# A change to a kernel

A Trainium2 kernel in Tile. Each change is traced through the code before it is run; then its result is given, and at the end why.

## The inputs

From the reference program:

~~~python
kernel_name = 'mk_seq_postln_d1_jaxref_r2_810fc7'
_drawn_inputs = setup_inputs
def setup_inputs(seed: int=0):
    np.random.seed(seed)
    _w = jnp.asarray
    def _L0_attn_setup():
        import jax, jax.numpy as jnp
        import numpy as np
        NUM_HEADS = 16
        key = jax.random.key(seed)
        kx, kq, kk, kv = jax.random.split(key, 4)
        N, S, D = (2, 2048, 512)
        scale = 1.0 / np.sqrt(D)
        x = jax.random.normal(kx, (N, S, D), dtype=jnp.float32)
        Wq = jax.random.normal(kq, (D, D), dtype=jnp.float32) * scale
        Wk = jax.random.normal(kk, (D, D), dtype=jnp.float32) * scale
        Wv = jax.random.normal(kv, (D, D), dtype=jnp.float32) * scale
        return {'x': x, 'Wq': Wq, 'Wk': Wk, 'Wv': Wv}
    _L0_attn_in = _L0_attn_setup()
    def _L0_ffn_setup():
        import jax, jax.numpy as jnp
        import numpy as np
        MAX_VAL = 100.0
        key = jax.random.key(seed)
        k1, k2, k3 = jax.random.split(key, 3)
        B, S, D_IN, D_OUT = (4, 4096, 512, 512)
        x = jax.random.normal(k1, (B, S, D_IN), dtype=jnp.float32)
        weights = jax.random.normal(k2, (D_OUT, D_IN), dtype=jnp.float32)
        scale = jnp.ones((D_OUT,), dtype=jnp.float32)
        bias = jax.random.normal(k3, (D_OUT,), dtype=jnp.float32)
        return {'x': x, 'weights': weights, 'scale': scale, 'bias': bias}
    _L0_ffn_in = _L0_ffn_setup()
    _d = {'L0_attn_x': _L0_attn_in['x'], 'L0_attn_Wq': _L0_attn_in['Wq'], 'L0_attn_Wk': _L0_attn_in['Wk'], 'L0_attn_Wv': _L0_attn_in['Wv'], 'L0_ffn_weights': _L0_ffn_in['weights'], 'L0_ffn_scale': _L0_ffn_in['scale'], 'L0_ffn_bias': _L0_ffn_in['bias']}
    _x0 = _d['L0_attn_x']
    _d['L0_attn_x'] = jax.random.normal(jax.random.fold_in(jax.random.key(seed), 1), (4, 2048, 512), dtype=_x0.dtype)
    del _x0
    return _d
def setup_inputs(seed=0):
    import zlib
    import numpy as np
    out = dict(_drawn_inputs(seed))
    spreads = {'L0_ffn_scale': (1.0, 0.2)}
    factors = {}
    for name, (base, spread) in spreads.items():
        noise = np.random.default_rng([zlib.crc32(name.encode()), seed]).standard_normal(out[name].shape)
        drawn = base * np.exp(spread * noise) if base else spread * noise
        out[name] = jnp.asarray(drawn.astype(out[name].dtype))
    for name, factor in factors.items():
        out[name] = (out[name] * factor).astype(out[name].dtype)
    return out
~~~

## The kernel

This version passes the check below.

~~~python
import math
from collections import defaultdict
from contextlib import ExitStack
import concourse.bass as bass
import concourse.tile as tile
from concourse import mybir
from concourse.bass import ds, ts
from concourse.masks import make_identity
from concourse._compat import with_exitstack
F32 = mybir.dt.float32
BF16 = mybir.dt.bfloat16
AF = mybir.ActivationFunctionType
ALU = mybir.AluOpType
AX = mybir.AxisListType
PSUM = bass.MemoryType.PSUM
@with_exitstack
def kernel_body(
    ctx: ExitStack,
    tc: tile.TileContext,
    x: bass.AP,
    wq: bass.AP,
    wk: bass.AP,
    wv: bass.AP,
    w_ffn: bass.AP,
    ffn_scale: bass.AP,
    ffn_bias: bass.AP,
    out: bass.AP,
):
    nc = tc.nc
    B, S, D = x.shape
    P = 128
    H = 16
    HD = D // H
    HG = 4
    NG = H // HG
    DC = D // P
    QB = 512
    NQB = S // QB
    NTQ = QB // P
    NT = S // P
    NKB = S // QB
    EPS = 1e-5
    MAX_VAL = 100.0
    SM_SCALE = 1.0 / math.sqrt(HD)
    STEPS = NQB * NT
    LEAD = NT + 2
    ctx.enter_context(tc.manual_schedule())
    const = ctx.enter_context(tc.tile_pool(name="const", bufs=1))
    xpool = ctx.enter_context(tc.tile_pool(name="xpool", bufs=NQB))
    stage = ctx.enter_context(tc.tile_pool(name="stage", bufs=4))
    xtpool = ctx.enter_context(tc.tile_pool(name="xtpool", bufs=NQB))
    kpool = ctx.enter_context(tc.tile_pool(name="kpool", bufs=2))
    qpool = ctx.enter_context(tc.tile_pool(name="qpool", bufs=3))
    vpool = ctx.enter_context(tc.tile_pool(name="vpool", bufs=2))
    ppool = ctx.enter_context(tc.tile_pool(name="ppool", bufs=3))
    apool = ctx.enter_context(tc.tile_pool(name="apool", bufs=2))
    work = ctx.enter_context(tc.tile_pool(name="work", bufs=2))
    once = ctx.enter_context(tc.tile_pool(name="once", bufs=1))
    small = ctx.enter_context(tc.tile_pool(name="small", bufs=2))
    psum = ctx.enter_context(tc.tile_pool(name="psum", bufs=1, space=PSUM))
    ps = psum.tile([P, 8, QB], F32, name="ps")
    SINGLE, SUMS = 6, 7
    free = list(range(7))
    def pairs(s):
        return [2 * ((s + i) % 3) for i in range(3)]
    def begin_step(s):
        X, Y, Z = pairs(s)
        free[:] = [Z, Z + 1, SINGLE, X, X + 1, Y, Y + 1]
    def bank(cols=QB):
        i = free.pop(0)
        free.append(i)
        return ps[:, i, :cols]
    def bank3(a, b):
        return bank(a * b).rearrange("p (a b) -> p a b", a=a)
    ident = const.tile([P, P], F32, name="ident")
    make_identity(nc, ident)
    ident_bf = const.tile([P, P], BF16, name="ident_bf")
    nc.vector.tensor_copy(ident_bf, ident)
    ones_bf = const.tile([P, P], BF16, name="ones_bf")
    nc.vector.memset(ones_bf, 1.0)
    ones = const.tile([P, HD], F32, name="ones")
    nc.vector.memset(ones, 1.0)
    power = const.tile([P, NTQ], F32, name="power")
    nc.vector.memset(power, -0.5)
    split = [const.tile([P, NTQ, HG, HD], BF16, name=f"split{i}") for i in range(2)]
    for t in split:
        nc.gpsimd.memset(t, 0.0)
    def load_weight(w, name):
        raw = xpool.tile([P, DC, D], F32, tag="xg", name=f"raw_{name}")
        nc.scalar.dma_start(out=raw, in_=w.rearrange("(c p) i -> p c i", p=P))
        return raw
    def transpose_weight(raw, name):
        wt = const.tile([P, DC, D], F32, name=f"{name}T")
        for ic in range(DC):
            pt = bank3(DC, P)
            for oc in range(DC):
                nc.tensor.transpose(pt[:, oc, :], raw[:, oc, ts(ic, P)], ident)
            nc.scalar.copy(wt[:, ic, :].rearrange("p (c o) -> p c o", c=DC), pt)
        return wt
    raws = {n: load_weight(w, n) for n, w in (("wk", wk), ("wq", wq), ("wv", wv), ("ws", w_ffn))}
    scale_t = const.tile([P, DC], F32, name="scale_t")
    nc.sync.dma_start(out=scale_t, in_=ffn_scale.rearrange("(c p) -> p c", p=P))
    bias_bc = const.tile([P, D], F32, name="bias_bc")
    nc.sync.dma_start(out=bias_bc, in_=ffn_bias.partition_broadcast(P))
    wkT = transpose_weight(raws["wk"], "wk")
    wqT = transpose_weight(raws["wq"], "wq")
    wvT = transpose_weight(raws["wv"], "wv")
    ws = raws["ws"]
    nc.vector.tensor_scalar(ws, ws, 0.0, 2.0, ALU.is_ge, ALU.mult)
    for oc in range(DC):
        nc.vector.tensor_scalar(
            ws[:, oc, :], ws[:, oc, :], 1.0, scale_t[:, oc : oc + 1], ALU.subtract, ALU.mult
        )
    wsT = transpose_weight(ws, "ws")
    xT = {}
    xg = {}
    kT = {}
    qT = {}
    vv = {}
    negm = {}
    parts = {}
    acc = {}
    outs = {}
    def transpose_x(b, g, j):
        if j == 0:
            xT[b, g] = xtpool.tile([P, DC, QB], F32, tag="xT", name=f"xT_{b}_{g}")
        xs = stage.tile([P, D], F32, tag="xs", name="xs")
        nc.sync.dma_start(out=xs, in_=x[b, ds(g * QB + j * P, P), :])
        pt = bank3(DC, P)
        for c in range(DC):
            nc.tensor.transpose(pt[:, c, :], xs[:, ts(c, P)], ident)
        nc.scalar.copy(xT[b, g][:, :, ts(j, P)], pt)
    def load_x(b, g):
        xg[b, g] = xpool.tile([P, NTQ, D], F32, tag="xg", name=f"x_{b}_{g}")
        nc.sync.dma_start(
            out=xg[b, g], in_=x[b, ds(g * QB, QB), :].rearrange("(j p) d -> p j d", p=P)
        )
    def piece(lhs, rhs, dst):
        pp = bank(P)
        for c in range(DC):
            nc.tensor.matmul(
                pp, lhsT=lhs(c), rhs=rhs(c), start=(c == 0), stop=(c == DC - 1)
            )
        nc.scalar.copy(dst, pp)
    def tokens(n, t):
        return lambda c: xT[n // NG, t // NTQ][:, c, ts(t % NTQ, P)]
    def weights(wT, n):
        return lambda c: wT[:, c, ts(n % NG, P)]
    def project_k(n, t):
        if n not in kT:
            kT[n] = kpool.tile([P, S], F32, tag="kT", name="kT")
        piece(weights(wkT, n), tokens(n, t), kT[n][:, ts(t, P)])
    def project_q(n, t):
        qb, j = divmod(t, NTQ)
        if (n, qb) not in qT:
            qT[n, qb] = qpool.tile([P, QB], F32, tag="qT", name="qT")
        piece(weights(wqT, n), tokens(n, t), qT[n, qb][:, ts(j, P)])
    def project_v(n, t):
        if n not in vv:
            vv[n] = vpool.tile([P, NT, P], F32, tag="vv", name="vv")
        piece(tokens(n, t), weights(wvT, n), vv[n][:, t, :])
    def max_unit(s, n, qb, u):
        qc, kb = divmod(u, NKB)
        if u == 0:
            parts[n, qb] = small.tile([P, NTQ, HG, NKB], F32, tag="part", name="part")
        part = parts[n, qb]
        banks = free[:HG]
        for h in range(HG):
            rows = slice(h * HD, (h + 1) * HD)
            nc.tensor.matmul(
                ps[:, banks[h], :], lhsT=qT[n, qb][rows, ts(qc, P)], rhs=kT[n][rows, ts(kb, QB)],
                start=True, stop=True,
            )
        X, Y, Z = pairs(s)
        left = [i for i in (Y, Y + 1, Z, Z + 1, X, X + 1, SINGLE) if i in banks]
        while left:
            i = left.pop(0)
            h, k = banks.index(i), 1
            if left and i % 2 == 0 and left[0] == i + 1 and banks[h + 1 : h + 2] == [i + 1]:
                left.pop(0)
                k = 2
            nc.vector.tensor_reduce(
                part[:, qc, h : h + k, kb], ps[:, i : i + k, :], AX.X, ALU.max, negate=True
            )
    def max_parts(n, qb):
        part = parts.pop((n, qb))
        nm = ps[:, SINGLE, : NTQ * HG].rearrange("p (q h) -> p q h", h=HG)
        sp = split[qb % 2]
        nc.vector.tensor_reduce(nm, part, AX.X, ALU.min)
        for t in range(3):
            nc.vector.tensor_copy(sp[:, :, :, t], nm)
            if t < 2:
                nc.vector.tensor_tensor(nm, nm, sp[:, :, :, t], ALU.subtract)
    def max_rows(n, qb):
        sp = split[qb % 2]
        pt = bank(QB // 2).bitcast(BF16)
        for qc in range(NTQ):
            nc.tensor.transpose(
                pt[:, ts(qc, P)], sp[:, qc, :, :].rearrange("p h d -> p (h d)"), ident_bf
            )
        negm[n, qb] = small.tile([P, QB], BF16, tag="negm", name="negm")
        nc.vector.tensor_copy(negm[n, qb], pt)
    def scores(s, n, qb, kc):
        X, Y, Z = pairs(s)
        banks = [ps[:, i, :] for i in (X, X + 1, Y, Y + 1)]
        for h in range(HG):
            rows = slice(h * HD, (h + 1) * HD)
            nc.tensor.matmul(
                banks[h], lhsT=ones_bf[rows, :], rhs=negm[n, qb][rows, :],
                start=True, stop=False,
            )
        for h in range(HG):
            rows = slice(h * HD, (h + 1) * HD)
            nc.tensor.matmul(
                banks[h], lhsT=kT[n][rows, ts(kc, P)], rhs=qT[n, qb][rows, :],
                start=False, stop=True,
            )
        p = ppool.tile([P, HG, QB], F32, tag="p", name="p")
        for h, i in ((0, X), (2, Y)):
            nc.scalar.activation(p[:, h : h + 2, :], ps[:, i : i + 2, :], AF.Exp, scale=SM_SCALE)
        return p
    def weighted(n, qb, kc, p, before):
        po = ps[:, SUMS, :]
        for h in range(HG):
            cols = slice(h * HD, (h + 1) * HD)
            nc.tensor.matmul(
                po[cols, :], lhsT=vv[n][:, kc, cols], rhs=p[:, h, :],
                start=(kc == 0), stop=(kc == NT - 1),
            )
        if kc == 1:
            acc[n, qb] = apool.tile([P, HG, QB], F32, tag="acc", name="acc")
        if kc > 0:
            a = acc[n, qb]
            nc.gpsimd.tensor_tensor(a, before if kc == 1 else a, p, ALU.add)
        if kc == NT - 1:
            oT = once.tile([P, QB], F32, tag="oT", name="oT")
            nc.scalar.copy(oT, po)
            outs[n, qb] = oT
    def denominators(n, qb):
        a = acc.pop((n, qb))
        pd = bank()
        for h in range(HG):
            nc.tensor.matmul(
                pd[h * HD : (h + 1) * HD, :], lhsT=ones, rhs=a[:, h, :],
                start=True, stop=True,
            )
        nc.vector.reciprocal(pd, pd)
        o = once.tile([P, QB], F32, tag="o", name="o")
        nc.vector.tensor_tensor(o, outs.pop((n, qb)), pd, ALU.mult)
        outs[n, qb] = o
    def add_attention(n, qb):
        b, g = divmod(n, NG)
        o = outs.pop((n, qb))
        pt = bank3(NTQ, P)
        for t in range(NTQ):
            nc.tensor.transpose(pt[:, t, :], o[:, ts(t, P)], ident)
        cols = xg[b, qb][:, :, ts(g, P)]
        nc.vector.tensor_tensor(cols, cols, pt, ALU.add)
    class Finish:
        def __init__(self, b, g):
            self.b, self.g = b, g
            self.mv, self.rs, self.nb, self.nT = {}, {}, {}, {}
        def row(self, j):
            return xg[self.b, self.g][:, j, :]
        def stats(self, i, j):
            if j == 0:
                self.mv[i] = small.tile([P, NTQ, 2], F32, tag=f"mv{i}", name="mv")
            st = small.tile([P, 6], F32, tag="st", name="st")
            nc.vector.bn_stats(st, self.row(j))
            nc.vector.bn_aggr(self.mv[i][:, j, :], st)
        def rstd(self, i):
            ve = small.tile([P, NTQ], F32, tag="ve", name="ve")
            nc.vector.tensor_scalar(ve, self.mv[i][:, :, 1], EPS, None, ALU.add)
            self.rs[i] = small.tile([P, NTQ], F32, tag=f"rs{i}", name="rs")
            nc.gpsimd.tensor_tensor(self.rs[i], ve, power, ALU.pow)
        def shift(self, i):
            self.nb[i] = small.tile([P, NTQ], F32, tag=f"nb{i}", name="nb")
            nc.vector.scalar_tensor_tensor(
                self.nb[i], self.mv[i][:, :, 0], -1.0, self.rs[i], ALU.mult, ALU.mult
            )
        def norm(self, i, j):
            nc.scalar.activation(
                self.row(j), self.row(j), AF.Identity,
                bias=self.nb[i][:, j : j + 1], scale=self.rs[i][:, j : j + 1],
            )
        def turn(self, j):
            pt = bank3(DC, P)
            for c in range(DC):
                nc.tensor.transpose(pt[:, c, :], self.row(j)[:, ts(c, P)], ident)
            self.nT[j] = work.tile([P, DC, P], F32, tag="nT", name="nT")
            nc.scalar.copy(self.nT[j], pt)
        def ffn(self, j, half):
            cols = ts(half, D // 2)
            py = bank(D // 2)
            for c in range(DC):
                nc.tensor.matmul(
                    py, lhsT=self.nT[j][:, c, :], rhs=wsT[:, c, cols],
                    start=(c == 0), stop=(c == DC - 1),
                )
            nc.vector.tensor_tensor(py, py, bias_bc[:, cols], ALU.add)
            nc.vector.tensor_scalar(py, py, MAX_VAL, -MAX_VAL, ALU.min, ALU.max)
            dst = self.row(j)[:, cols]
            nc.vector.tensor_tensor(dst, dst, py, ALU.add)
        def store(self):
            nc.sync.dma_start(
                out=out[self.b, ds(self.g * QB, QB), :].rearrange("(j p) d -> p j d", p=P),
                in_=xg[self.b, self.g],
            )
    N = B * NG
    total = N * STEPS
    beside, behind = defaultdict(list), defaultdict(list)
    load = defaultdict(float)
    def at(step, f, *args, cost=0.0):
        (beside if cost else behind)[step].append(lambda: f(*args))
        load[step] += cost
    def between(first, last, f, *args, cost):
        step = min(range(first, last + 1), key=lambda s: (load[s], s))
        at(step, f, *args, cost=cost)
    for n in range(N):
        b, g = divmod(n, NG)
        s0 = n * STEPS
        for qb in range(NQB):
            first = s0 + NT * qb
            at(first - 3, max_parts, n, qb)
            at(first - 1, max_rows, n, qb, cost=0.3)
            last = first + NT - 1
            at(last + 3, denominators, n, qb, cost=1.0)
            at(last + 4, add_attention, n, qb, cost=0.6)
            if g == NG - 1:
                f = Finish(b, qb)
                for j in range(NTQ):
                    at(last + 5 + j, f.stats, 1, j)
                at(last + 8, f.rstd, 1)
                at(last + 10, f.shift, 1)
                for j in range(NTQ):
                    at(last + 10 + 3 * j, f.norm, 1, j)
                    at(last + 12 + 3 * j, f.turn, j, cost=0.5)
                    at(last + 13 + 3 * j, f.ffn, j, 0, cost=1.7)
                    at(last + 14 + 3 * j, f.ffn, j, 1, cost=1.7)
                    at(last + 14 + 3 * j, f.stats, 2, j)
                at(last + 24, f.rstd, 2)
                at(last + 26, f.shift, 2)
                for j in range(NTQ):
                    at(last + 26 + j, f.norm, 2, j)
                at(last + 29, f.store)
    for n in range(N):
        b, g = divmod(n, NG)
        s0 = n * STEPS
        ready = [s0 - STEPS + 1] * NQB
        if g == 0:
            for i in range(NQB):
                at(s0 + 16 * i - 2, load_x, b, i)
                start = s0 - STEPS + (2, 10, 20, 31)[i]
                for j in range(NTQ):
                    at(start + j, transpose_x, b, i, j, cost=0.5)
                ready[i] = start + NTQ + 1
        for t in range(NT):
            between(ready[t // NTQ], s0 - LEAD - 1, project_k, n, t, cost=1.0)
        for t in range(NT):
            qb, j = divmod(t, NTQ)
            last = s0 + NT * qb - LEAD + NTQ * j - 1
            if g == NG - 1:
                last = min(last, s0 + (0, 9, 19, 30)[qb])
            between(max(s0 + NT * (qb - 2), s0 - 40), last, project_q, n, t, cost=1.0)
        for t in range(NT):
            between(max(s0 - 40, ready[t // NTQ]), s0 - 1, project_v, n, t, cost=1.0)
    held = before = None
    lo, hi = min(beside), max(max(beside), max(behind))
    for s in range(lo, hi + 1):
        now = None
        begin_step(s)
        if 0 <= s < total:
            n, at_n = divmod(s, STEPS)
            qb, kc = divmod(at_n, NT)
            now = (n, qb, kc, scores(s, n, qb, kc))
        for f in beside[s]:
            f()
        if 0 <= s + LEAD < total:
            n, at_n = divmod(s + LEAD, STEPS)
            max_unit(s, n, *divmod(at_n, NT))
        if held is not None:
            weighted(*held, before)
            before = held[3]
        held = now
        for f in behind[s]:
            f()
_INS = [
    "L0_attn_x",
    "L0_attn_Wq",
    "L0_attn_Wk",
    "L0_attn_Wv",
    "L0_ffn_weights",
    "L0_ffn_scale",
    "L0_ffn_bias",
]
_OUTS = [((4, 2048, 512), "float32")]
def kernel(**inputs):
    import numpy as _np
    import concourse.bacc as _bacc
    import concourse.tile as _tile
    from concourse import mybir as _mybir
    from concourse.bass_utils import run_bass_kernel_spmd as _run
    nc = _bacc.Bacc("TRN2", target_bir_lowering=False, num_devices=1)
    arrays, args = {}, []
    for name in _INS:
        a = _np.ascontiguousarray(inputs[name])
        arrays[f"in_{name}_dram"] = a
        args.append(nc.dram_tensor(f"in_{name}_dram", a.shape, _mybir.dt.from_np(a.dtype), kind="ExternalInput").ap())
    for i, (shape, dtype) in enumerate(_OUTS):
        dt = _mybir.dt.from_np(_np.dtype(dtype))
        args.append(nc.dram_tensor(f"out_{i}_dram", shape, dt, kind="ExternalOutput").ap())
    with _tile.TileContext(nc) as tc:
        kernel_body(tc, *args)
    r = _run(nc, [arrays], core_ids=[0])
    got = tuple(r.results[0][f"out_{i}_dram"] for i in range(len(_OUTS)))
    return got[0]
~~~

## The check

Each version is built for the chip and then run in the instruction-level simulator with its race detector on. The run must end, and the outputs must be finite and agree with the reference within bounds. A version can fail by a data race, a semaphore race, a deadlock, NaN or inf, wrong values, a read of memory that it has not written, or a refusal by the build. The simulator fills memory that was never written with NaN and refuses most reads of bytes that still belong to an earlier tile. Tile gives a tile its slot at its first write; tiles of one tag take their slots in the order in which the code first writes them, while other ready work may be reordered; a deadlock over slots is found when the kernel is built.

## Change 1, to the kernel above

~~~diff
--- before.py
+++ after.py
@@ -43,11 +43,14 @@
     MAX_VAL = 100.0
     SM_SCALE = 1.0 / math.sqrt(HD)
     STEPS = NQB * NT
+    THIRDS = (0, 172, 344, D)
     LEAD = NT + 2
     ctx.enter_context(tc.manual_schedule())
     const = ctx.enter_context(tc.tile_pool(name="const", bufs=1))
-    xpool = ctx.enter_context(tc.tile_pool(name="xpool", bufs=NQB))
+    xpool = ctx.enter_context(tc.tile_pool(name="xpool", bufs=2))
     stage = ctx.enter_context(tc.tile_pool(name="stage", bufs=4))
+    cpool = ctx.enter_context(tc.tile_pool(name="cpool", bufs=2))
+    dram = ctx.enter_context(tc.tile_pool(name="dram", bufs=1, space=bass.MemoryType.DRAM))
     xtpool = ctx.enter_context(tc.tile_pool(name="xtpool", bufs=NQB))
     kpool = ctx.enter_context(tc.tile_pool(name="kpool", bufs=2))
     qpool = ctx.enter_context(tc.tile_pool(name="qpool", bufs=3))
@@ -60,18 +63,24 @@
     psum = ctx.enter_context(tc.tile_pool(name="psum", bufs=1, space=PSUM))
     ps = psum.tile([P, 8, QB], F32, name="ps")
     SINGLE, SUMS = 6, 7
-    free = list(range(7))
+    used = []
+    order = list(range(7))
     def pairs(s):
         return [2 * ((s + i) % 3) for i in range(3)]
     def begin_step(s):
         X, Y, Z = pairs(s)
-        free[:] = [Z, Z + 1, SINGLE, X, X + 1, Y, Y + 1]
+        used.clear()
+        order[:] = [Z, Z + 1, SINGLE] + ([] if 0 <= s < total else [X, X + 1, Y, Y + 1])
     def bank(cols=QB):
-        i = free.pop(0)
-        free.append(i)
+        i = order[len(used) % len(order)]
+        used.append(i)
         return ps[:, i, :cols]
     def bank3(a, b):
         return bank(a * b).rearrange("p (a b) -> p a b", a=a)
+    def max_banks(s):
+        X, Y, Z = pairs(s)
+        fresh = [i for i in (Z, Z + 1, SINGLE) if i not in used]
+        return (fresh + [X, X + 1] + [i for i in (Z, Z + 1, SINGLE) if i in used])[:HG]
     ident = const.tile([P, P], F32, name="ident")
     make_identity(nc, ident)
     ident_bf = const.tile([P, P], BF16, name="ident_bf")
@@ -86,7 +95,10 @@
     for t in split:
         nc.gpsimd.memset(t, 0.0)
     def load_weight(w, name):
-        raw = xpool.tile([P, DC, D], F32, tag="xg", name=f"raw_{name}")
+        if name == "ws":
+            raw = xpool.tile([P, DC, D], F32, tag="xg", name="raw_ws")
+        else:
+            raw = ppool.tile([P, DC, D], F32, tag="p", name=f"raw_{name}")
         nc.scalar.dma_start(out=raw, in_=w.rearrange("(c p) i -> p c i", p=P))
         return raw
     def transpose_weight(raw, name):
@@ -113,7 +125,10 @@
         )
     wsT = transpose_weight(ws, "ws")
     xT = {}
+    xin = {}
+    res = {}
     xg = {}
+    xc = {}
     kT = {}
     qT = {}
     vv = {}
@@ -121,20 +136,22 @@
     parts = {}
     acc = {}
     outs = {}
+    rec = {}
+    coming = [(b, g, j) for b in range(B) for g in range(NQB) for j in range(NTQ)]
+    def load_x():
+        if coming:
+            b, g, j = coming.pop(0)
+            xin[b, g, j] = stage.tile([P, D], F32, tag="xs", name="xs")
+            nc.sync.dma_start(out=xin[b, g, j], in_=x[b, ds(g * QB + j * P, P), :])
     def transpose_x(b, g, j):
         if j == 0:
             xT[b, g] = xtpool.tile([P, DC, QB], F32, tag="xT", name=f"xT_{b}_{g}")
-        xs = stage.tile([P, D], F32, tag="xs", name="xs")
-        nc.sync.dma_start(out=xs, in_=x[b, ds(g * QB + j * P, P), :])
+        xs = xin.pop((b, g, j))
         pt = bank3(DC, P)
         for c in range(DC):
             nc.tensor.transpose(pt[:, c, :], xs[:, ts(c, P)], ident)
-        nc.scalar.copy(xT[b, g][:, :, ts(j, P)], pt)
-    def load_x(b, g):
-        xg[b, g] = xpool.tile([P, NTQ, D], F32, tag="xg", name=f"x_{b}_{g}")
-        nc.sync.dma_start(
-            out=xg[b, g], in_=x[b, ds(g * QB, QB), :].rearrange("(j p) d -> p j d", p=P)
-        )
+        nc.vector.tensor_copy(xT[b, g][:, :, ts(j, P)], pt)
+        load_x()
     def piece(lhs, rhs, dst):
         pp = bank(P)
         for c in range(DC):
@@ -164,7 +181,9 @@
         if u == 0:
             parts[n, qb] = small.tile([P, NTQ, HG, NKB], F32, tag="part", name="part")
         part = parts[n, qb]
-        banks = free[:HG]
+        banks = max_banks(s)
+        if n == qb == 0:
+            kb, qc = divmod(u, NTQ)
         for h in range(HG):
             rows = slice(h * HD, (h + 1) * HD)
             nc.tensor.matmul(
@@ -219,14 +238,14 @@
         for h, i in ((0, X), (2, Y)):
             nc.scalar.activation(p[:, h : h + 2, :], ps[:, i : i + 2, :], AF.Exp, scale=SM_SCALE)
         return p
-    def weighted(n, qb, kc, p, before):
-        po = ps[:, SUMS, :]
+    def weighted(n, qb, kc, p, some):
         for h in range(HG):
             cols = slice(h * HD, (h + 1) * HD)
             nc.tensor.matmul(
-                po[cols, :], lhsT=vv[n][:, kc, cols], rhs=p[:, h, :],
+                ps[cols, SUMS, some], lhsT=vv[n][:, kc, cols], rhs=p[:, h, some],
                 start=(kc == 0), stop=(kc == NT - 1),
             )
+    def add_up(n, qb, kc, p, before):
         if kc == 1:
             acc[n, qb] = apool.tile([P, HG, QB], F32, tag="acc", name="acc")
         if kc > 0:
@@ -234,7 +253,7 @@
             nc.gpsimd.tensor_tensor(a, before if kc == 1 else a, p, ALU.add)
         if kc == NT - 1:
             oT = once.tile([P, QB], F32, tag="oT", name="oT")
-            nc.scalar.copy(oT, po)
+            nc.scalar.copy(oT, ps[:, SUMS, :])
             outs[n, qb] = oT
     def denominators(n, qb):
         a = acc.pop((n, qb))
@@ -244,22 +263,47 @@
                 pd[h * HD : (h + 1) * HD, :], lhsT=ones, rhs=a[:, h, :],
                 start=True, stop=True,
             )
-        nc.vector.reciprocal(pd, pd)
-        o = once.tile([P, QB], F32, tag="o", name="o")
-        nc.vector.tensor_tensor(o, outs.pop((n, qb)), pd, ALU.mult)
-        outs[n, qb] = o
+        dT = once.tile([P, QB], F32, tag="dT", name="dT")
+        nc.vector.tensor_copy(dT, pd)
+        acc[n, qb] = dT
+    def turn_back(src):
+        pt = bank3(NTQ, P)
+        for t in range(NTQ):
+            nc.tensor.transpose(pt[:, t, :], src[:, ts(t, P)], ident)
+        return pt.rearrange("p t (h r) -> p t h r", h=HG)
+    def reciprocals(n, qb):
+        pd = turn_back(acc.pop((n, qb)))
+        rec[n, qb] = small.tile([P, NTQ, HG, 1], F32, tag="rec", name="rec")
+        nc.vector.reciprocal(rec[n, qb], pd[:, :, :, 0:1])
+    def load_columns(n, qb):
+        b, g = divmod(n, NG)
+        xc[n, qb] = cpool.tile([P, NTQ, P], F32, tag="xc", name="xc")
+        nc.sync.dma_start(
+            out=xc[n, qb],
+            in_=x[b, ds(qb * QB, QB), ts(g, P)].rearrange("(j p) d -> p j d", p=P),
+        )
     def add_attention(n, qb):
         b, g = divmod(n, NG)
-        o = outs.pop((n, qb))
-        pt = bank3(NTQ, P)
-        for t in range(NTQ):
-            nc.tensor.transpose(pt[:, t, :], o[:, ts(t, P)], ident)
-        cols = xg[b, qb][:, :, ts(g, P)]
-        nc.vector.tensor_tensor(cols, cols, pt, ALU.add)
+        pt = turn_back(outs.pop((n, qb)))
+        by = rec.pop((n, qb)).to_broadcast([P, NTQ, HG, HD])
+        nc.vector.tensor_tensor(pt, pt, by, ALU.mult)
+        cols = xc.pop((n, qb))
+        nc.vector.tensor_tensor(cols, cols, pt.rearrange("p t h r -> p t (h r)"), ALU.add)
+        if g == 0:
+            res[b, qb] = dram.tile([QB, D], F32, tag=f"res{qb}", name=f"res_{b}_{qb}", bufs=2)
+        nc.sync.dma_start(
+            out=res[b, qb][:, ts(g, P)].rearrange("(j p) d -> p j d", p=P), in_=cols
+        )
     class Finish:
         def __init__(self, b, g):
             self.b, self.g = b, g
             self.mv, self.rs, self.nb, self.nT = {}, {}, {}, {}
+        def load(self):
+            xg[self.b, self.g] = xpool.tile([P, NTQ, D], F32, tag="xg", name="xg")
+            nc.sync.dma_start(
+                out=xg[self.b, self.g],
+                in_=res.pop((self.b, self.g)).rearrange("(j p) d -> p j d", p=P),
+            )
         def row(self, j):
             return xg[self.b, self.g][:, j, :]
         def stats(self, i, j):
@@ -288,10 +332,10 @@
             for c in range(DC):
                 nc.tensor.transpose(pt[:, c, :], self.row(j)[:, ts(c, P)], ident)
             self.nT[j] = work.tile([P, DC, P], F32, tag="nT", name="nT")
-            nc.scalar.copy(self.nT[j], pt)
-        def ffn(self, j, half):
-            cols = ts(half, D // 2)
-            py = bank(D // 2)
+            nc.vector.tensor_copy(self.nT[j], pt)
+        def ffn(self, j, third):
+            cols = slice(THIRDS[third], THIRDS[third + 1])
+            py = bank(cols.stop - cols.start)
             for c in range(DC):
                 nc.tensor.matmul(
                     py, lhsT=self.nT[j][:, c, :], rhs=wsT[:, c, cols],
@@ -304,86 +348,124 @@
         def store(self):
             nc.sync.dma_start(
                 out=out[self.b, ds(self.g * QB, QB), :].rearrange("(j p) d -> p j d", p=P),
-                in_=xg[self.b, self.g],
+                in_=xg.pop((self.b, self.g)),
             )
     N = B * NG
     total = N * STEPS
-    beside, behind = defaultdict(list), defaultdict(list)
-    load = defaultdict(float)
-    def at(step, f, *args, cost=0.0):
-        (beside if cost else behind)[step].append(lambda: f(*args))
-        load[step] += cost
-    def between(first, last, f, *args, cost):
-        step = min(range(first, last + 1), key=lambda s: (load[s], s))
-        at(step, f, *args, cost=cost)
-    for n in range(N):
-        b, g = divmod(n, NG)
-        s0 = n * STEPS
-        for qb in range(NQB):
-            first = s0 + NT * qb
-            at(first - 3, max_parts, n, qb)
-            at(first - 1, max_rows, n, qb, cost=0.3)
-            last = first + NT - 1
-            at(last + 3, denominators, n, qb, cost=1.0)
-            at(last + 4, add_attention, n, qb, cost=0.6)
-            if g == NG - 1:
-                f = Finish(b, qb)
-                for j in range(NTQ):
-                    at(last + 5 + j, f.stats, 1, j)
-                at(last + 8, f.rstd, 1)
-                at(last + 10, f.shift, 1)
-                for j in range(NTQ):
-                    at(last + 10 + 3 * j, f.norm, 1, j)
-                    at(last + 12 + 3 * j, f.turn, j, cost=0.5)
-                    at(last + 13 + 3 * j, f.ffn, j, 0, cost=1.7)
-                    at(last + 14 + 3 * j, f.ffn, j, 1, cost=1.7)
-                    at(last + 14 + 3 * j, f.stats, 2, j)
-                at(last + 24, f.rstd, 2)
-                at(last + 26, f.shift, 2)
-                for j in range(NTQ):
-                    at(last + 26 + j, f.norm, 2, j)
-                at(last + 29, f.store)
+    behind = defaultdict(list)
+    tasks = {"small": [], "big": []}
+    done = {}
+    def at(step, f, *args):
+        behind[step].append(lambda: f(*args))
+    def task(kind, first, last, f, *args, after=None, gap=1):
+        tasks[kind].append((last, first, len(tasks[kind]), f, args, after, gap))
+        return kind, len(tasks[kind]) - 1
+    def finish(b, qb, a, every):
+        f = Finish(b, qb)
+        at(a, f.load)
+        for j in range(NTQ):
+            at(a + 3 + j // 2, f.stats, 1, j)
+        at(a + 4, f.rstd, 1)
+        at(a + 6, f.shift, 1)
+        for j in range(NTQ):
+            t = a + 7 + every * j
+            at(t, f.norm, 1, j)
+            turned = task("small", t + 1, t + 3, f.turn, j)
+            for k in range(3):
+                task("big", t + 2, t + max(every, 6), f.ffn, j, k, after=turned)
+            at(t + max(every, 6), f.stats, 2, j)
+        e = a + 7 + every * (NTQ - 1) + max(every, 6)
+        at(e, f.rstd, 2)
+        at(e + 2, f.shift, 2)
+        for j in range(NTQ):
+            at(e + 2 + j // 2, f.norm, 2, j)
+        at(e + 3, f.store)
+    turned = {}
+    start = -LEAD - 9
     for n in range(N):
         b, g = divmod(n, NG)
         s0 = n * STEPS
         ready = [s0 - STEPS + 1] * NQB
-        if g == 0:
-            for i in range(NQB):
-                at(s0 + 16 * i - 2, load_x, b, i)
-                start = s0 - STEPS + (2, 10, 20, 31)[i]
-                for j in range(NTQ):
-                    at(start + j, transpose_x, b, i, j, cost=0.5)
-                ready[i] = start + NTQ + 1
+        for i in range(NQB):
+            if g:
+                break
+            first = start if n == 0 else s0 - STEPS + (2, 10, 20, 31)[i]
+            last = -LEAD + NTQ * i - 2 if n == 0 else first + 2 * NTQ
+            for j in range(NTQ):
+                turned[b, i, j] = task("small", first, last, transpose_x, b, i, j)
+            ready[i] = first
         for t in range(NT):
-            between(ready[t // NTQ], s0 - LEAD - 1, project_k, n, t, cost=1.0)
-        for t in range(NT):
-            qb, j = divmod(t, NTQ)
-            last = s0 + NT * qb - LEAD + NTQ * j - 1
+            i, j = divmod(t, NTQ)
+            free = s0 - STEPS + 1 if n else start
+            task("big", max(free, ready[i]), s0 - LEAD - 1 + i * (1 if n else NTQ),
+                 project_k, n, t, after=turned[b, i, j])
+            last = s0 + NT * i - LEAD + NTQ * j - 1
+            if n == 0 and i == 0:
+                last = -LEAD - 1
             if g == NG - 1:
-                last = min(last, s0 + (0, 9, 19, 30)[qb])
-            between(max(s0 + NT * (qb - 2), s0 - 40), last, project_q, n, t, cost=1.0)
-        for t in range(NT):
-            between(max(s0 - 40, ready[t // NTQ]), s0 - 1, project_v, n, t, cost=1.0)
+                last = min(last, s0 + (0, 9, 19, 30)[i])
+            task("big", max(s0 + NT * (i - 2), start), last, project_q, n, t,
+                 after=turned[b, i, j])
+            task("big", max(s0 - STEPS + 2, ready[i], start), s0 + t if n == 0 else s0 - 1,
+                 project_v, n, t, after=turned[b, i, j])
+        for qb in range(NQB):
+            first = s0 + NT * qb
+            last = first + NT - 1
+            at(first - 3, max_parts, n, qb)
+            task("small", first - 1, first - 1, max_rows, n, qb)
+            at(last + 2, load_columns, n, qb)
+            d = task("big", last + 4, last + 7, denominators, n, qb)
+            r = task("small", last + 5, last + 9, reciprocals, n, qb, after=d)
+            task("small", last + 6, last + 11, add_attention, n, qb, after=r)
+            if g == NG - 1:
+                if b < B - 1:
+                    every = 13 if b < B - 2 else 9
+                    finish(b, qb, (b + 1) * NG * STEPS + 4 + qb * (5 * every - 1), every)
+                else:
+                    finish(b, qb, last + 13, 3)
+    def choose(s):
+        chosen = []
+        for kind in ("small", "big"):
+            some = sorted(t for t in tasks[kind] if t[1] <= s and t[2] not in gone[kind])
+            some = [t for t in some if t[5] is None or done.get(t[5], s) + t[6] <= s]
+            must = [t for t in some if t[0] <= s]
+            for t in must or some[:1]:
+                gone[kind].add(t[2])
+                done[kind, t[2]] = s
+                chosen.append(t)
+        return chosen
+    for _ in range(4):
+        load_x()
+    gone = {"small": set(), "big": set()}
     held = before = None
-    lo, hi = min(beside), max(max(beside), max(behind))
-    for s in range(lo, hi + 1):
+    s = start - 1
+    while s < total or len(gone["big"]) < len(tasks["big"]) or s <= max(behind):
         now = None
         begin_step(s)
         if 0 <= s < total:
             n, at_n = divmod(s, STEPS)
             qb, kc = divmod(at_n, NT)
             now = (n, qb, kc, scores(s, n, qb, kc))
-        for f in beside[s]:
-            f()
-        if 0 <= s + LEAD < total:
-            n, at_n = divmod(s + LEAD, STEPS)
-            max_unit(s, n, *divmod(at_n, NT))
+        fillers = choose(s)
+        for t in fillers:
+            t[3](*t[4])
+        if fillers or (held is not None and held[2] in (0, NT - 1)):
+            cut = (slice(0, 0), slice(0, QB))
+        else:
+            cut = (slice(0, QB - P), slice(QB - P, QB))
+        for i in range(2):
+            if held is not None and cut[i].stop > cut[i].start:
+                weighted(*held, cut[i])
+            if i == 0 and 0 <= s + LEAD < total:
+                n, at_n = divmod(s + LEAD, STEPS)
+                max_unit(s, n, *divmod(at_n, NT))
         if held is not None:
-            weighted(*held, before)
+            add_up(*held, before)
             before = held[3]
         held = now
         for f in behind[s]:
             f()
+        s += 1
 _INS = [
     "L0_attn_x",
     "L0_attn_Wq",
~~~

### Trace

1. The diff, hunk by hunk.
- Pools: `xpool` 4→2 buffers; new `cpool` (2) and DRAM pool `dram`.
- Banks: `order`/`used` replace `free`; new `max_banks`.
- Weights: wk, wq and wv are staged in tag `p`, ws in `xg`.
- x: `load_x` prefetches into tag `xs`; `transpose_x` pops, and copies on VectorE.
- `max_unit`: new banks, and kb/qc swapped for n=qb=0.
- `weighted` takes a column slice; `add_up` is split off.
- `denominators`, `reciprocals`, `load_columns`, `add_attention`: tags `dT`, `rec`, `xc` and DRAM `res{qb}`.
- `Finish.load` reads DRAM; ffn runs in thirds.
- The scheduler becomes deadline tasks plus `choose`.

2. Space. `xpool` drops from 32 to 16 KiB per partition, `cpool` adds 2×2 KiB, `dT` replaces `o`, and `rec` is 2×64 B. A raw weight is 4·512·4 = 8 KiB, the size of `p`. The total shrinks.

3. Weight staging. Three raws fill the three `p` slots; ws takes one `xg` slot. The first `p` of `scores` is written at step 0, after every `transpose_weight` in program order. The slot wait points backwards.

4. Can `xin.pop` miss, or can a stage slot be taken too early? Four calls to `load_x()` fill (0,0,0..3). Each transpose pops one, reads it, then loads the next, so slot 5 waits only for transposes already written. Tasks sort by (last, first, index). For n=0 the lasts are -20, -16, -12, -8 and all firsts -27; for later b, the windows start at s0-62, -54, -44, -33 and end 8 later. Both `must` and `some[:1]` keep the order of `coming`. Closed.

5. Are K, Q and V written before use? LEAD=18, start=-27. The four transposes of group 0 are chosen at -27..-24. K and Q of group 0 have deadline -19, and `max_unit` begins at -18. There the swapped `kb, qc = divmod(u, NTQ)` needs all four qc and kb=0. K group i has deadline -19+4i against a need at -18+4i; its transposes end by -20+4i, and gap 1 holds. For n>0, kb=i is needed at s0-18+i, with deadline s0-19+i. Q block 1 has deadlines -3+4j against -2+4j. V for n=0 has deadline t; `weighted` with kc=t runs at t+1, after the fillers. A dependent task not yet eligible gives `s+1 <= s`, false, so it cannot run early.

6. Slot reuse. kT[n] starts at s0-63; kT[n-2] is last read at s0-65. vv[n] starts at s0-62; vv[n-2] is last read at s0-64. Absolute Q block B starts at 16B-32; block B-3 is last read at 16B-33. For xT, the g=3 Q readers end by s0+9, +19, +30 in groups 1 to 3 (group 0 by -7), while overwrites begin at s0+10, +20, +31 (group 0 at +2); its V ends at s0-1. For `p`, p(s) replaces p(s-3), last read as `before` at s-1. Every old reader precedes the new writer.

7. Can `max_banks` give a duplicate or too few? The candidates are the Z, Z+1, SINGLE set split by `used`, plus X, X+1: five distinct banks, four taken. Unused: [Z,Z+1,6,X]. Z used: [Z+1,6,X,X+1]. All three used: [X,X+1,Z,Z+1]. Reductions fuse only when `banks[h + 1 : h + 2] == [i + 1]`, so head indices match. The four row tiles write four different banks; by the Trainium skill's PSUM page, different row tiles cannot access the same PSUM bank at the same time. Reusing X after `scores` needs the Exp's read to be over; all of these are slices of the tracked tile `ps`, so that wait is generated. SUMS=7 is in neither list while attention runs.

8. Does the split `weighted` break accumulation? By the Trainium skill's PSUM page, `first_mm` clears the whole bank in the written quadrant, so two starting halves would matter. But `held[2] in (0, NT - 1)` forces `(slice(0,0), slice(0,QB))` at kc=0 and 15; the empty piece is skipped. At kc=7 with no filler, 0:384 and 384:512 both have start=False and add onto set bits. With fillers, 0:512 goes once. Each column receives each kc once. `add_up` copies SUMS after kc=15, and the next kc=0 waits for that copy. Closed.

9. Normalisation. `dT` holds each head's sum on its 32 partitions. After `turn_back`, columns are (t, h, r), so r=0 is the head's denominator. `rec` is [128,4,4,1] broadcast to 32. The multiply has one PSUM input and one SBUF input on VectorE, and so has the add into `xc`: legal. No GpSimd operand is in PSUM. For a block ending at `last`, oT is written at last+1, xc at last+2, d at +4..+7, r at +5..+9, add at +6..+11; the next oT is at last+17. The two `acc` and `rec` slots and the single dT and oT are free in time.

10. DRAM residuals. g=0..3 write disjoint 128-column strips of res[b,qb]. Batch 0's last add for qb=3 is by 266, and its load is at 260+192=452. Batch 3 loads at last+13 after an add by last+11. res[2,0] is first written after 512, while res[0,·] is last loaded at 452; res[3] begins past 768, and res[1] is loaded by 708. The DMA page says completion, not queue order, makes data visible; the tile's tracked write-to-read dependency supplies that wait. `bufs=2` on the tile call is an unseen API detail, as are `to_broadcast` and `rearrange` taken directly on a tile.

11. Finish. Every=13: load a, store a+62, next load a+64. Every=9: store a+46, next a+44, with two slots; the third is at a+88. Every=3: store a+25, spacing 16, third load a+32. At every=3, nT[j] is last read by t+6, and nT[j+2] begins at t+7; the next group's first turn is at a+24, after a+22. `stats(2,j)` at t+6 follows the fillers; `rstd` was appended after it in the same step, and store after the last norms. Thirds 172, 172, 168 cover 512 and fit one bank. ffn changes a row only after `turned`, and `nT` is a copy.

12. Termination. `behind[s]` inserts key s, but s+1 exceeds it, so `max(behind)` does not extend the loop for ever. All tasks reach deadlines with predecessors done. `total` and `gone` are bound before the loop calls their users. On the sync queue each DMA waits only on work written earlier, so no cycle forms.

13. Forecast. The riskiest new accesses are the column-split accumulation in bank 7, closed by `held[2] in (0, NT - 1)`, and the DRAM round trip, closed by the tracked tile and the load steps. What remains is builder acceptance of the new call forms. A pass is expected.

Verdict before the run: it passes the check (chance of passing: 85 in 100).

### Result

The version passed the check.

## Why change 1 passed

A near version deadlocked:

~~~text
DeadlockException: Deadlock detected!
Tile xg_32198 (needed by I-32199, InstDMACopy from kernel.py::303) is waiting for a slot of tag 'xg' (without tag= or offset=, a tile's tag is its name) of pool 'xpool' (bufs=2); all of that tag's slots are held by xg_30933, xg_31666.
If the tiles on a line above must be live at the same time, raise bufs= for their tag or give some of them another tag.
  line 493, in kernel: with _tile.TileContext(nc) as tc:
~~~

From that version to this one:

~~~diff
--- before.py
+++ after.py
@@ -420,5 +420,6 @@
             if g == NG - 1:
                 if b < B - 1:
-                    finish(b, qb, (b + 1) * NG * STEPS + qb * STEPS + 4, 13)
+                    every = 13 if b < B - 2 else 9
+                    finish(b, qb, (b + 1) * NG * STEPS + 4 + qb * (5 * every - 1), every)
                 else:
                     finish(b, qb, last + 13, 3)
~~~

The near version failed at tag `xg`, cut from four slots to `bufs=2`, where batch 2's finishing meets batch 3's. Recounted from the code, batch 3's groups call `finish(b, qb, last + 13, 3)`, with loads at steps 988, 1004, 1020 and 1036 and each store 25 steps after its load.

In this version batch 2 takes `every = 9`. Its loads fall at 772 + 44·qb, so the last is at 904 and its store, 46 steps later, at 950. Both slots are released before 988. Inside batch 3 the first store (1013) precedes the third load (1020).

In the near version batch 2 kept 13 and a spacing of `STEPS` (64). Its last group loads at 964 and stores at 1026. Batch 3 loads at 988, then again at 1004, before the stores at 1013 and 1026 are written. That load finds both slots held.

The message reports exactly this kind of wait: `xg_32198`, needed by an `InstDMACopy`, while `xg_30933` and `xg_31666` hold the tag. They are likely the loads at 1004, 964 and 988. For batches 0 and 1 the two formulas agree, since 5·13−1 = 64. The deciding rule, first writes in code order with a slot freed only after its tile's last access, in a kernel where `tc.manual_schedule()` makes each engine issue in the order written, comes from the stated Tile behaviour, the code and the message.

The trace in hindsight. The forecast was right. Step 11 came nearest to deciding it: its offsets (a+62, a+46, a+25) recount correctly, as does its two-slot test inside each value of `every`. It never laid batch 2's last store (950) beside batch 3's loads (988, 1004), the one crossing where the near version failed. Step 12's "so no cycle forms" therefore rested on an unfinished count, though its conclusion holds here. The result settles step 10's doubts about `bufs=2` on the tile call and about `to_broadcast` and `rearrange` on a tile: the builder accepts them. It does not show chip behaviour.

To carry over. When a schedule change cuts a tag's slots and different groups use different cadences, in a kernel whose written order `tc.manual_schedule()` fixes, list absolute load and store steps across each change of cadence, and check that no load is written while all slots belong to tiles whose last access comes later.
